# A change to a kernel

A Trainium2 kernel in Tile. Each change is traced through the code before it is run; then its result is given, and at the end why.

## The kernel

This version passes the check below. Parts that the changes do not touch are left out, as marked.

~~~python
from contextlib import ExitStack
import concourse.bass as bass
import concourse.tile as tile
from concourse import mybir
from concourse.bass import ds
from concourse.masks import make_identity
from concourse._compat import with_exitstack
F32 = mybir.dt.float32
I32 = mybir.dt.int32
AF = mybir.ActivationFunctionType
ALU = mybir.AluOpType
AX = mybir.AxisListType
PSUM = bass.MemoryType.PSUM
DRAM = bass.MemoryType.DRAM
P = 128
D = 128
GT = 8
GE = GT * P
W = 128
WG = 512
GL = 4
# ... lines 22 to 28 stand in the diff
    batches = []
    n0 = 0
    while n0 < n_nodes:
        nt = min(NB, (n_nodes - n0) // P)
        rows = P if nt else n_nodes - n0
        nt = max(nt, 1)
        batches.append((n0, rows, nt))
        n0 += rows * nt
    return batches
def last_groups(n_nodes, n_edges):
    ng = -(-n_edges // GE)
    ends = [n0 + rows * nt for n0, rows, nt in batches_of(n_nodes)]
    return [min(ng - 1, -(-(end * n_edges // n_nodes + SLACK) // GE)) for end in ends]
def starts_needed(n_nodes, n_edges):
    ng = -(-n_edges // GE)
    need = [0] * ng
    for (n0, rows, nt), e in zip(batches_of(n_nodes), last_groups(n_nodes, n_edges)):
        for g in range(e + 1, ng):
            need[g] = n0 + rows * nt
    return need
@with_exitstack
def kernel_body(
    ctx: ExitStack,
    tc: tile.TileContext,
    n_edges: int,
    x: bass.AP,
    src_t: bass.AP,
    dst_t: bass.AP,
    ef_t: bass.AP,
    need: bass.AP,
    w_rel_t: bass.AP,
    w_root_t: bass.AP,
    b_rel: bass.AP,
    we1: bass.AP,
    be1: bass.AP,
    we2: bass.AP,
    be2: bass.AP,
    wn1: bass.AP,
    bn1: bass.AP,
    wn2: bass.AP,
    bn2: bass.AP,
    out: bass.AP,
):
    nc = tc.nc
    N = x.shape[0]
    EF = ef_t.shape[0]
    NT = src_t.shape[1]
    NG = NT // GT
    NW = -(-N // WG)
    assert NG <= 512 and N + W <= NW * WG
    batches = batches_of(N)
    ready = last_groups(N, n_edges)
    NBT = len(batches)
    def rows_of(ap, n0, rows, nt):
        return ap[n0 : n0 + rows * nt, :].rearrange("(t p) d -> p t d", p=rows)
    def all_rows(t, rows, nt):
        return t.unsqueeze(1).to_broadcast([P, NB, D])[:rows, :nt, :]
    const = ctx.enter_context(tc.tile_pool(name="const", bufs=1))
    dram = ctx.enter_context(tc.tile_pool(name="dram", bufs=1, space=DRAM))
    def single(shape, name, dtype=F32):
        return const.tile(shape, dtype, name=name)
    h0_d = dram.tile([N, D], F32, name="h0_d")
    h1_d = dram.tile([N, D], F32, name="h1_d")
    agg = single([P, NW * WG], "agg")
    keep = single([P, -(-N // P), D], "keep")
    src_sb = single([P, NT], "src_sb", I32)
    rel = single([P, NG, GT], "rel")
    base_i = single([1, NG], "base_i", I32)
    bad_i = single([1, 1], "bad_i", I32)
    w_root_sb, w_rel_sb = single([D, D], "w_root_sb"), single([D, D], "w_rel_sb")
    we1_sb, we2_sb = single([EF, D], "we1_sb"), single([D, D], "we2_sb")
    wn1_sb, wn2_sb = single([D, D], "wn1_sb"), single([D, D], "wn2_sb")
    be1_sb, bn1_sb = single([D, 1], "be1_sb"), single([D, 1], "bn1_sb")
    be2_sb = single([P, D], "be2_sb")
    b_rel_r, bn2_r = single([1, NB, D], "b_rel_r"), single([1, NB, D], "bn2_r")
    ident, iota = single([P, P], "ident"), single([P, WG], "iota")
    eps, ones_c, ones_r = single([P, 1], "eps"), single([P, 1], "ones_c"), single([1, P], "ones_r")
    with (
        tc.tile_pool(name="fast", bufs=1) as fp,
        tc.tile_pool(name="fast_ps", bufs=1, space=PSUM) as pp,
# ... lines 109 to 142 stand in the diff
            if sem not in sems:
                sems[sem], counts[sem] = tc.alloc_semaphore(f"s_{sem}"), 0
            ins.then_inc(sems[sem], by)
            counts[sem] += by
            return sem, counts[sem]
        def at(engine, *needs):
            best = {}
            for need_ in needs:
                if need_ is not None:
                    best[need_[0]] = max(best.get(need_[0], 0), need_[1])
            for sem, n in best.items():
# ... lines 154 to 201 stand in the diff
            at(V, inc(ins, "dve"))
            for t in range(n):
                ins = V.bn_aggr(mv_[:rows, t, :], st_[:rows, t, :])
            at(A, inc(ins, "dve"))
            ins = A.activation(sd_[:rows, :n], mv_[:rows, :n, 1], AF.Sqrt, bias=eps[:rows])
            return inc(ins, "act")
        def scales(n, rows, mv_, sd_, rs_, nm_, deviations):
            at(V, deviations)
            ins = V.reciprocal(rs_[:rows, :n], sd_[:rows, :n])
            at(V, inc(ins, "dve"))
            ins = V.scalar_tensor_tensor(
                nm_[:rows, :n], mv_[:rows, :n, 0], -1.0, rs_[:rows, :n], op0=ALU.mult, op1=ALU.mult
            )
            return inc(ins, "dve")
        def normalized(h, xr, n, rows, rs_, nm_):
            for t in range(n):
                ins = A.activation(
                    h[:rows, t, :], xr[:rows, t, :], AF.Relu,
# ... lines 220 to 342 stand in the diff
        def node_keep(b):
            n0, rows, nt = batches[b]
            t0 = n0 // P
            at(V, done["h1", b])
            ins = V.tensor_add(keep[:rows, t0 : t0 + nt, :], op[:rows, :nt, :], h1[b % 2][:rows, :nt, :])
            done["keep", b] = inc(ins, "dve")
        def node_hidden(b):
# ... lines 350 to 358 stand in the diff
            t0 = n0 // P
            at(T, done["hid2", b])
            T.matmul(op[:rows, :nt, :], ones_r[:, :rows], bn2_r[:, :nt, :], start=True, stop=False)
            for t in range(nt):
                ins = T.matmul(
                    op[:rows, t, :], hid2[0][:, t * rows : (t + 1) * rows], wn2_sb,
# ... lines 365 to 376 stand in the diff
            ins = S.dma_start(out=dst_i, in_=dst_t.rearrange("p (g t) -> p g t", t=GT))
            done["dst"] = inc(ins, "dst", 16)
            if first < NT:
                ins = S.dma_start(out=src_sb[:, first:], in_=src_t[:, first:])
            done["src", 1] = inc(ins, "src1", 16) if first < NT else done["src", 0]
            done["need"] = inc(S.dma_start(out=need_f, in_=need), "need", 16)
            for t, ap_ in (
                (w_root_sb, w_root_t), (w_rel_sb, w_rel_t), (we1_sb, we1), (we2_sb, we2),
                (wn1_sb, wn1), (wn2_sb, wn2), (be1_sb, be1), (bn1_sb, bn1),
                (be2_sb, be2.to_broadcast([P, D])),
                (b_rel_r, b_rel.unsqueeze(1).to_broadcast([1, NB, D])),
                (bn2_r, bn2.unsqueeze(1).to_broadcast([1, NB, D])),
            ):
                done["const"] = inc(A.dma_start(out=t, in_=ap_), "const", 16)
            ins = G.iota(
                iota, pattern=[[1, WG]], base=0, channel_multiplier=0,
                allow_small_or_imprecise_dtypes=True,
            )
            done["iota"] = inc(ins, "pool")
            at(G, inc(G.memset(ident, 0.0), "pool"))
            ins = G.affine_select(
                out=ident, in_=ident, compare_op=ALU.not_equal, fill=1.0, base=0,
                pattern=[[-1, P]], channel_multiplier=1,
            )
            done["ident"] = inc(ins, "pool")
            V.memset(eps, EPS)
            V.memset(ones_c, 1.0)
            done["ones"] = inc(V.memset(ones_r, 1.0), "dve")
            at(A, done["ones"])
            at(V, done["iota"])
            V.tensor_copy(io, iota[:, :W])
            at(V, done["dst"])
            V.tensor_copy(base_i, dst_i[0:1, :, 0])
            ins = V.tensor_copy(base_f, dst_i[0:1, :, 0])
            at(T, inc(ins, "dve"), done["ones"])
            ins = T.matmul(b4[:, :NG], ones_r, base_f, start=True, stop=True)
            base_ps = inc(ins, "pe")
            at(V, base_ps)
            ins = V.tensor_sub(rel, dst_i, b4[:, :NG].unsqueeze(2).to_broadcast([P, NG, GT]))
            done["rel"] = inc(ins, "dve")
            done["agg"] = inc(V.memset(agg, 0.0), "dve")
            def check_a():
                room = keep.rearrange("p t d -> p (t d)")[:, : NT].rearrange("p (g t) -> p g t", t=GT)
                at(V, done["rel"], done["need"])
                ins = V.tensor_scalar(room, rel, 0.0, None, op0=ALU.is_ge)
                at(V, inc(ins, "dve"))
                ins = V.scalar_tensor_tensor(room, rel, float(W), room, op0=ALU.is_lt, op1=ALU.mult)
                at(V, inc(ins, "dve"))
                V.tensor_reduce(inside_n, room, AX.XY, ALU.add)
                ins = V.tensor_tensor(count, base_f, need_f, ALU.is_lt)
                at(V, inc(ins, "dve"))
                ins = V.tensor_reduce(total[:, 1:2], count, AX.X, ALU.add)
                at(T, inc(ins, "dve"))
                ins = T.matmul(b4[0:1, :1], ones_c, inside_n, start=True, stop=True)
                done["inside"] = inc(ins, "pe")
            def check_b():
                at(V, done["inside"])
                ins = V.tensor_scalar(total[:, 0:1], b4[0:1, :1], -1.0, float(n_edges), op0=ALU.mult, op1=ALU.add)
# ... lines 435 to 497 stand in the diff
        tc.tile_pool(name="slow_ps", bufs=1, space=PSUM) as pp,
    ):
        def norm_relu(xt, rows, nt):
            st = sp.tile([P, NB, 6], F32, name="st")
            mv = sp.tile([P, NB, 2], F32, name="mv")
            for t in range(nt):
                nc.vector.bn_stats(st[:rows, t, :], xt[:rows, t, :])
                nc.vector.bn_aggr(mv[:rows, t, :], st[:rows, t, :])
            sd = sp.tile([P, NB], F32, name="sd")
            nc.scalar.activation(sd[:rows, :nt], mv[:rows, :nt, 1], AF.Sqrt, bias=eps[:rows])
            rs = sp.tile([P, NB], F32, name="rs")
            nc.vector.reciprocal(rs[:rows, :nt], sd[:rows, :nt])
            nm = sp.tile([P, NB], F32, name="nm")
            nc.vector.scalar_tensor_tensor(
                nm[:rows, :nt], mv[:rows, :nt, 0], -1.0, rs[:rows, :nt], op0=ALU.mult, op1=ALU.mult
            )
            h = sp.tile([P, NB, D], F32, name="h")
            for t in range(nt):
                nc.scalar.activation(
                    h[:rows, t, :], xt[:rows, t, :], AF.Relu,
                    bias=nm[:rows, t : t + 1], scale=rs[:rows, t : t + 1],
                )
            return h
        def all_edges(h_d, weighted):
            nc.vector.memset(agg, 0.0)
            with tc.For_i(0, NG, 1) as g:
                idx = sp.tile([P, GT], I32, name="idx")
                nc.sync.dma_start(out=idx, in_=src_t[:, ds(g * GT, GT)])
                to_i = sp.tile([P, GT], I32, name="to_i")
                nc.sync.dma_start(out=to_i, in_=dst_t[:, ds(g * GT, GT)])
                to = sp.tile([P, GT], F32, name="to")
                nc.vector.tensor_copy(to, to_i)
                hs = sp.tile([P, GT, D], F32, name="hs")
                for t in range(GT):
                    nc.gpsimd.indirect_dma_start(
                        out=hs[:, t, :], out_offset=None, in_=h_d,
                        in_offset=bass.IndirectOffsetOnAxis(ap=idx[:, t : t + 1], axis=0),
                    )
                if weighted:
                    ef = sp.tile([EF, GE], F32, name="ef")
                    nc.sync.dma_start(out=ef, in_=ef_t[:, ds(g * GE, GE)])
                    for c in range(0, GT, NB):
                        hp = pp.tile([P, NB * P], F32, name="hp")
                        nc.tensor.matmul(
                            hp, we1_sb, ef[:, c * P : (c + NB) * P], start=True, stop=True
                        )
                        hid = sp.tile([P, NB * P], F32, name="hid")
                        nc.scalar.activation(hid, hp, AF.Silu, bias=be1_sb)
                        wp = pp.tile([P, NB, D], F32, name="wp")
                        for t in range(NB):
                            nc.tensor.matmul(
                                wp[:, t, :], hid[:, t * P : (t + 1) * P], we2_sb,
                                start=True, stop=True,
                            )
                        msg = sp.tile([P, NB, D], F32, name="msg")
                        nc.vector.tensor_add(msg, wp, all_rows(be2_sb, P, NB))
                        nc.vector.tensor_mul(hs[:, c : c + NB, :], msg, hs[:, c : c + NB, :])
                for w in range(NW):
                    off = sp.tile([P, GT], F32, name="off")
                    nc.vector.tensor_scalar_add(off, to, float(-w * WG))
                    oh = sp.tile([P, GT, WG], F32, name="oh")
                    nc.vector.tensor_tensor(
                        oh,
                        iota.unsqueeze(1).to_broadcast([P, GT, WG]),
                        off.unsqueeze(2).to_broadcast([P, GT, WG]),
                        ALU.is_equal,
                    )
                    ap = pp.tile([P, WG], F32, name="ap")
                    for t in range(GT):
                        nc.tensor.matmul(
                            ap, hs[:, t, :], oh[:, t, :], start=(t == 0), stop=(t == GT - 1)
                        )
                    part = agg[:, w * WG : (w + 1) * WG]
                    nc.vector.tensor_add(part, part, ap)
        bad = nc.values_load(bad_i[0:1, 0:1], min_val=0, max_val=NT * P + NG)
        with tc.If(bad > 0):
            for n0, rows, nt in batches:
                xt = sp.tile([P, NB, D], F32, name="xt")
                nc.sync.dma_start(out=xt[:rows, :nt, :], in_=rows_of(x, n0, rows, nt))
                h = norm_relu(xt, rows, nt)
                nc.sync.dma_start(out=rows_of(h0_d, n0, rows, nt), in_=h[:rows, :nt, :])
                tp = pp.tile([P, NB, P], F32, name="tp")
                for t in range(nt):
                    nc.tensor.transpose(tp[:, t, :rows], h[:rows, t, :], ident[:rows, :rows])
                hT = sp.tile([P, NB, P], F32, name="hT")
                nc.scalar.copy(hT[:, :nt, :rows], tp[:, :nt, :rows])
                rp = pp.tile([P, NB, D], F32, name="rp")
                nc.tensor.matmul(
                    rp[:rows, :nt, :], ones_r[:, :rows], b_rel_r[:, :nt, :], start=True, stop=False
                )
                for t in range(nt):
                    nc.tensor.matmul(
                        rp[:rows, t, :], hT[:, t, :rows], w_root_sb, start=False, stop=(t == nt - 1)
                    )
                nc.vector.tensor_add(
                    keep[:rows, n0 // P : n0 // P + nt, :], rp[:rows, :nt, :], xt[:rows, :nt, :]
                )
            all_edges(h0_d, False)
            for n0, rows, nt in batches:
                op = pp.tile([P, NB, D], F32, name="op")
                for t in range(nt):
                    s = n0 + t * rows
                    nc.tensor.matmul(
                        op[:rows, t, :], agg[:, s : s + rows], w_rel_sb, start=True, stop=True
                    )
                kt = keep[:rows, n0 // P : n0 // P + nt, :]
                nc.vector.tensor_add(kt, op[:rows, :nt, :], kt)
                h = norm_relu(keep[:, n0 // P : n0 // P + nt, :], rows, nt)
                nc.sync.dma_start(out=rows_of(h1_d, n0, rows, nt), in_=h[:rows, :nt, :])
                nc.vector.tensor_add(kt, kt, h[:rows, :nt, :])
            all_edges(h1_d, True)
            for n0, rows, nt in batches:
                m = rows * nt
                hp = pp.tile([P, NB * P], F32, name="hp")
                nc.tensor.matmul(hp[:, :m], wn1_sb, agg[:, n0 : n0 + m], start=True, stop=True)
                hid = sp.tile([P, NB * P], F32, name="hid")
                nc.scalar.activation(hid[:, :m], hp[:, :m], AF.Silu, bias=bn1_sb)
                op = pp.tile([P, NB, D], F32, name="op")
                nc.tensor.matmul(
                    op[:rows, :nt, :], ones_r[:, :rows], bn2_r[:, :nt, :], start=True, stop=False
                )
                for t in range(nt):
                    nc.tensor.matmul(
                        op[:rows, t, :], hid[:, t * rows : (t + 1) * rows], wn2_sb,
                        start=False, stop=(t == nt - 1),
                    )
                ot = sp.tile([P, NB, D], F32, name="ot")
                nc.vector.tensor_add(
                    ot[:rows, :nt, :], op[:rows, :nt, :], keep[:rows, n0 // P : n0 // P + nt, :]
                )
                nc.sync.dma_start(out=rows_of(out, n0, rows, nt), in_=ot[:rows, :nt, :])
def kernel(**inputs):
# ... lines 630 to 633 left out
    n_edges = a["src"].shape[0]
    pad = -n_edges % GE
    def by_tile(v, fill):
        return np.pad(v, (0, pad), constant_values=fill).reshape(-1, P).T
    arrays = {
        "x": a["x"],
        "src_t": by_tile(a["src"], 0),
        "dst_t": by_tile(a["dst"], -1),
        "ef_t": np.pad(a["edge_attr_50"].T, ((0, 0), (0, pad))),
        "need": np.array([starts_needed(a["x"].shape[0], n_edges)], np.float32),
        "w_rel_t": a["L0_gnn_W_rel"].T,
        "w_root_t": a["L0_gnn_W_root"].T,
# ... lines 646 to 657 left out
    args = [
        nc.dram_tensor(k, v.shape, mybir.dt.from_np(v.dtype), kind="ExternalInput").ap()
        for k, v in arrays.items()
    ]
    args.append(nc.dram_tensor("out_x", a["x"].shape, F32, kind="ExternalOutput").ap())
    with tile.TileContext(nc) as tc:
        kernel_body(tc, n_edges, *args)
    r = run_bass_kernel_spmd(nc, [arrays], core_ids=[0])
    return r.results[0]["out_x"]
~~~

## The check

Each version is built for the chip and then run in the instruction-level simulator with its race detector on. The run must end, and the outputs must be finite and agree with the reference within bounds. A version can fail by a data race, a semaphore race, a deadlock, NaN or inf, wrong values, a read of memory that it has not written, or a refusal by the build. The simulator fills memory that was never written with NaN and refuses most reads of bytes that still belong to an earlier tile. Tile gives a tile its slot at its first write; tiles of one tag take their slots in the order in which the code first writes them, while other ready work may be reordered; a deadlock over slots is found when the kernel is built. The race detector takes semaphore waits and drains, with what follows from them, as order. Queue order serves between TensorE's matmuls and transposes, except in the row-tile case below; on another engine it does not order a compute instruction's write after an earlier compute instruction's read, whatever the distance. It also counts as data races, when nothing orders them, two engines on one PSUM bank and 32-partition quadrant, reads included; two matmuls from different row tiles of one tiling mode into one bank and quadrant; and two Pool instructions in which different Q7 cores both read or both write the same 16 partitions, the cores being counted from each operand's start partition. A wait on an engine's compute instruction covers its earlier compute instructions. Most reads of SBUF or PSUM bytes last written under another tensor's name are refused, padding included.

## Change 1, to the kernel above

~~~diff
--- before.py
+++ after.py
@@ -22,7 +22,8 @@
 NB = 4
 HB = 6
 OB = 3
-EB = 2
+EG = 2
+FG = 16
 SLACK = 3 * GE // 2
 EPS = 1e-5
 def batches_of(n_nodes):
@@ -109,34 +110,34 @@
     ):
         def many(n, shape, name, dtype=F32):
             return [fp.tile(shape, dtype, name=f"{name}{i}") for i in range(n)]
-        dst_i, = many(1, [P, NG, GT], "dst_i", I32)
         base_f, need_f, count = (many(1, [1, NG], n)[0] for n in ("base_f", "need_f", "count"))
         inside_n, = many(1, [P, 1], "inside_n")
         total, = many(1, [1, 2], "total")
         hs = many(HB, [P, GT, D], "hs")
         oh = many(OB, [P, GT, W], "oh")
-        ef = many(EB, [EF, GE], "ef")
-        hid = many(2, [P, NB * P], "hid")
+        ef = many(2, [P, EG * GE], "ef")
+        dst_i = ef[1][:, :NT].bitcast(I32).rearrange("p (g t) -> p g t", t=GT)
+        hid = many(2, [P, GT * P], "hid")
         st, mv = many(2, [P, NB, 6], "st"), many(2, [P, NB, 2], "mv")
         sd, rs, nm = many(2, [P, NB], "sd"), many(2, [P, NB], "rs"), many(2, [P, NB], "nm")
-        stn, = many(1, [P, NB, 6], "stn")
-        mvn, = many(1, [P, NB, 2], "mvn")
-        sdn, rsn, nmn = (many(1, [P, NB], n)[0] for n in ("sdn", "rsn", "nmn"))
+        stn, mvn = many(2, [P, NB, 6], "stn"), many(2, [P, NB, 2], "mvn")
+        sdn, rsn, nmn = (many(2, [P, NB], n) for n in ("sdn", "rsn", "nmn"))
         xt = many(3, [P, NB, D], "xt")
-        h0 = many(1, [P, NB, D], "h0")
-        hT = many(3, [P, NB, P], "hT")
-        h1 = many(2, [P, NB, D], "h1")
+        hT = many(1, [P, NB, P], "hT")
+        h0 = many(3, [P, NB, D], "h0")
+        h1 = h0[:2]
         hid2 = many(1, [P, NB * P], "hid2")
-        ot = many(2, [P, NB, D], "ot")
-        io_b, ap0, ap1, b3, b4, b5, b6, b7 = (
-            pp.tile([P, WG], F32, name=f"bank{i}") for i in range(8)
-        )
+        ot = xt
+        assert NT <= EG * GE
+        io_b, ap0, ap1, b3 = (pp.tile([P, WG], F32, name=f"bank{i}") for i in range(4))
+        hp_b, wp_b = (pp.tile([P, 2 * WG], F32, name=f"pair{i}") for i in range(2))
         io, ap = io_b[:, :W], [ap0[:, :W], ap1[:, :W]]
-        wp = [b.rearrange("p (t d) -> p t d", d=D) for b in (b3, b4)]
-        tp = b3.rearrange("p (t d) -> p t d", d=P)
-        op = b5.rearrange("p (t d) -> p t d", d=D)
-        hp = [b6, b7]
-        AB, WB = len(ap), len(wp)
+        op = b3.rearrange("p (t d) -> p t d", d=D)
+        wp = wp_b.rearrange("p (t d) -> p t d", d=D)
+        tp = wp_b[:, :WG].rearrange("p (t d) -> p t d", d=P)
+        rp = wp_b[:, WG:].rearrange("p (t d) -> p t d", d=D)
+        b4 = hp_b[:, :WG]
+        AB = len(ap)
         V, A, T, G, S = nc.vector, nc.scalar, nc.tensor, nc.gpsimd, nc.sync
         sems, counts, seen, done = {}, {}, {}, {}
         def inc(ins, sem, by=1):
@@ -154,48 +155,34 @@
                 if n > seen.get((engine.engine, sem), 0):
                     seen[engine.engine, sem] = n
                     engine.wait_ge(sems[sem], n)
-        halves = []
-        tiles_of, last = {}, {}
-        for g in range(NG):
-            for c in range(2):
-                n = max(0, min(NB, -(-(n_edges - g * GE) // P) - c * NB))
-                tiles_of[g, c] = n
-                if n:
-                    last[g] = c
-                    halves.append((g, c))
-        place = {k: i for i, k in enumerate(halves)}
+        tiles_of = [min(GT, -(-(n_edges - g * GE) // P)) for g in range(NG)]
         def fetch(layer, g):
-            for t in range(GT):
-                c = t // NB
-                if t - c * NB >= tiles_of[g, c]:
-                    continue
-                if t == 0:
-                    k = layer * NG + g
-                    at(G, done["src", 0 if g < 8 else 1], done.get(("ap", k - HB)))
-                    if layer:
-                        at(G, *(done["h1 out", b] for b in range(max(0, NBT - 2), NBT)))
+            k = layer * NG + g
+            at(G, done["src", 0 if g < 8 else 1], done.get(("ap", k - HB)))
+            if layer:
+                at(G, *(done["h1 out", b] for b in range(max(0, NBT - 2), NBT)))
+            elif g >= FG:
+                at(G, *(done["h0 out", b] for b in range(max(0, NBT - 3), NBT)))
+            for t in range(tiles_of[g]):
                 ins = G.indirect_dma_start(
-                    out=hs[(layer * NG + g) % HB][:, t, :], out_offset=None,
-                    in_=h1_d if layer else x,
+                    out=hs[k % HB][:, t, :], out_offset=None,
+                    in_=h1_d if layer else x if g < FG else h0_d,
                     in_offset=bass.IndirectOffsetOnAxis(
                         ap=src_sb[:, g * GT + t : g * GT + t + 1], axis=0
                     ),
                 )
-                done["hs", layer, g, c] = inc(ins, f"hs{(layer * NG + g) % HB}_{c}", 16)
-        def rows_in(layer, g):
-            return hs[(layer * NG + g) % HB]
+                done["hs", k] = inc(ins, f"hs{k % HB}", 16)
         def compare(layer, g):
-            n = tiles_of[g, 0] + tiles_of[g, 1]
+            n = tiles_of[g]
             k = layer * NG + g
             at(V, done.get(("ap", k - OB)), done["rel"])
-            ins = V.tensor_tensor(
+            return V.tensor_tensor(
                 oh[k % OB][:, :n, :],
                 io.unsqueeze(1).to_broadcast([P, n, W]),
                 rel[:, g, :n].unsqueeze(2).to_broadcast([P, n, W]),
                 ALU.is_equal,
             )
-            done["oh", k] = inc(ins, "dve")
-        def stats(layer, xr, n, rows, st_, mv_, sd_, free):
+        def stats(xr, n, rows, st_, mv_, sd_, free):
             at(V, *free)
             for t in range(n):
                 ins = V.bn_stats(st_[:rows, t, :], xr[:rows, t, :])
@@ -220,123 +207,139 @@
                     bias=nm_[:rows, t : t + 1], scale=rs_[:rows, t : t + 1],
                 )
             return inc(ins, "act")
-        def norm_a(i):
-            g, c = halves[i]
-            xr = rows_in(0, g)[:, c * NB : (c + 1) * NB, :]
-            b = i % 2
-            done["sd", i] = stats(
-                0, xr, tiles_of[g, c], P, st[b], mv[b], sd[b],
-                (done["hs", 0, g, c], done.get(("h", i - 2))),
-            )
-        def norm_b(i):
-            g, c = halves[i]
-            xr = rows_in(0, g)[:, c * NB : (c + 1) * NB, :]
-            b, n = i % 2, tiles_of[g, c]
-            at(A, scales(n, P, mv[b], sd[b], rs[b], nm[b], done["sd", i]))
-            done["h", i] = normalized(xr, xr, n, P, rs[b], nm[b])
+        def norm(g):
+            for c in range(0, tiles_of[g], NB):
+                n = min(NB, tiles_of[g] - c)
+                xr = hs[g % HB][:, c : c + NB, :]
+                b = c // NB
+                dev = stats(xr, n, P, st[b], mv[b], sd[b], (done["hs", g], done.get(("h", b))))
+                at(A, scales(n, P, mv[b], sd[b], rs[b], nm[b], dev))
+                done["h", b] = normalized(xr, xr, n, P, rs[b], nm[b])
+            done["h of", g] = done["h", b]
         def load(g):
-            n = (tiles_of[g, 0] + tiles_of[g, 1]) * P
-            if g >= EB:
-                at(S, done["hp", place[g - EB, last[g - EB]]])
-            ins = S.dma_start(out=ef[g % EB][:, :n], in_=ef_t[:, g * GE : g * GE + n])
-            done["ef", g] = inc(ins, f"ef{g % EB}", 16)
-        def hidden(i):
-            g, c = halves[i]
-            n = tiles_of[g, c] * P
-            at(T, done["ef", g], done.get(("hid", i - 2)), done["const"])
-            ins = T.matmul(
-                hp[i % 2][:, :n], we1_sb, ef[g % EB][:, c * NB * P : c * NB * P + n],
-                start=True, stop=True,
-            )
-            done["hp", i] = inc(ins, "pe")
-            at(A, done["hp", i], done.get(("wp", i - 2)))
-            ins = A.activation(hid[i % 2][:, :n], hp[i % 2][:, :n], AF.Silu, bias=be1_sb)
-            done["hid", i] = inc(ins, "act")
-            if c == last[g] and g + EB < NG:
-                load(g + EB)
-        def weigh(i):
-            g, c = halves[i]
-            n = tiles_of[g, c]
-            at(T, done["hid", i], done.get(("msg", i - WB)), done["hT free"])
+            n = min(EG, NG - g)
+            e = ef[g // EG % 2]
+            at(S, done.get(("hp", g - EG - 1)))
+            ins = S.dma_start(
+                out=e[:EF, : n * GE].rearrange("f (g e) -> g f e", e=GE),
+                in_=ef_t[:, g * GE : (g + n) * GE].rearrange("f (g e) -> g f e", e=GE),
+            )
+            done["ef", g // EG] = inc(ins, f"ef{g // EG % 2}", 16)
+        def hidden(g):
+            n = tiles_of[g] * P
+            if g % EG == 0:
+                load(g)
+            at(T, done["ef", g // EG], done.get(("hid", g - 1)), done["const"])
+            e = ef[g // EG % 2][:EF, g % EG * GE : (g % EG + 1) * GE]
+            for c in range(0, n, WG):
+                m = min(WG, n - c)
+                ins = T.matmul(hp_b[:, c : c + m], we1_sb, e[:, c : c + m], start=True, stop=True)
+            done["hp", g] = inc(ins, "pe")
+            at(A, done["hp", g], done.get(("wp", g - 2)))
+            ins = A.activation(hid[g % 2][:, :n], hp_b[:, :n], AF.Silu, bias=be1_sb)
+            done["hid", g] = inc(ins, "act")
+        def weigh(g):
+            n = tiles_of[g]
+            at(T, done["hid", g], done.get(("msg", g - 1)), done["keep", NBT - 1])
             for t in range(n):
                 ins = T.matmul(
-                    wp[i % WB][:, t, :], hid[i % 2][:, t * P : (t + 1) * P], we2_sb,
-                    start=True, stop=True,
-                )
-            done["wp", i] = inc(ins, "pe")
-            w = wp[i % WB][:, :n, :]
-            h = rows_in(1, g)[:, c * NB : c * NB + n, :]
-            at(V, done["wp", i])
-            ins = V.tensor_add(w, w, all_rows(be2_sb, P, n))
-            at(V, inc(ins, "dve"), done["hs", 1, g, c])
-            done["msg", i] = inc(V.tensor_mul(h, w, h), "dve")
-        def scatter(layer, i):
-            g, c = halves[i]
+                    wp[:, t, :], hid[g % 2][:, t * P : (t + 1) * P], we2_sb, start=True, stop=True
+                )
+            done["wp", g] = inc(ins, "pe")
+            compare(1, g)
+            at(V, done["wp", g])
+            w, h = wp[:, :n, :], hs[(NG + g) % HB][:, :n, :]
+            ins = V.tensor_add(w, w, be2_sb.unsqueeze(1).to_broadcast([P, n, D]))
+            at(V, inc(ins, "dve"), done["hs", NG + g])
+            done["msg", g] = inc(V.tensor_mul(h, w, h), "dve")
+        def scatter(layer, g):
             k = layer * NG + g
-            at(T, done["msg", i] if layer else done["h", i], done["oh", k], done.get(("add", k - AB)))
-            for t in range(tiles_of[g, c]):
+            if layer:
+                at(T, done["msg", g])
+            else:
+                at(T, done["h of", g] if g < FG else done["hs", k], done["oh", k])
+            at(T, done.get(("add", k - AB)))
+            for t in range(tiles_of[g]):
                 ins = T.matmul(
-                    ap[k % AB], rows_in(layer, g)[:, c * NB + t, :], oh[k % OB][:, c * NB + t, :],
-                    start=(c == 0 and t == 0), stop=(c == last[g] and t == tiles_of[g, c] - 1),
-                )
-            if c == last[g]:
-                done["ap", k] = inc(ins, "pe")
+                    ap[k % AB], hs[k % HB][:, t, :], oh[k % OB][:, t, :],
+                    start=(t == 0), stop=(t == tiles_of[g] - 1),
+                )
+            done["ap", k] = inc(ins, "pe")
         firsts = {}
         def add(layer, g):
             k = layer * NG + g
             if g % GL == 0:
-                _, firsts[k // 1] = nc.values_load_multi_w_load_instructions(
+                _, firsts[k] = nc.values_load_multi_w_load_instructions(
                     base_i[0:1, g : min(g + GL, NG)],
                     engines=[mybir.EngineType.DVE], min_val=0, max_val=N - 1,
                 )
             at(V, done["ap", k], done.get(("add", k - 1)), done["agg"])
             window = agg[:, ds(firsts[k - g % GL][g % GL], W)]
             done["add", k] = inc(V.tensor_add(window, window, ap[k % AB]), "dve")
+            return done["add", k]
         def node_load(b):
             n0, rows, nt = batches[b]
-            at(S, done.get(("x1", b - 3)))
+            at(S, done.get(("kept", b - 3)))
             ins = S.dma_start(out=xt[b % 3][:rows, :nt, :], in_=rows_of(x, n0, rows, nt))
             done["xt", b] = inc(ins, f"xt{b % 3}", 16)
         def node_root(b):
             n0, rows, nt = batches[b]
-            xr = xt[b % 3]
-            dev = stats(0, xr, nt, rows, stn, mvn, sdn, (done["xt", b], done.get("nodes act")))
-            at(A, scales(nt, rows, mvn, sdn, rsn, nmn, dev), done.get(("tp", b - 1)))
-            at(T, normalized(h0[0], xr, nt, rows, rsn, nmn), done.get(("hT", b - 1)), done["ident"])
+            t0 = n0 // P
+            xr, h = xt[b % 3], h0[b % 3]
+            dev = stats(xr, nt, rows, stn[0], mvn[0], sdn[0], (done["xt", b], done.get("h0")))
+            at(A, scales(nt, rows, mvn[0], sdn[0], rsn[0], nmn[0], dev))
+            at(A, done.get(("h0 out", b - 3)), done.get(("tp", b - 3)))
+            done["h0"] = normalized(h, xr, nt, rows, rsn[0], nmn[0])
+            at(S, done["h0"])
+            ins = S.dma_start(out=rows_of(h0_d, n0, rows, nt), in_=h[:rows, :nt, :])
+            done["h0 out", b] = inc(ins, f"h0out{b % 3}", 16)
+            at(T, done["h0"], done.get(("hT", b - 1)), done["ident"])
             for t in range(nt):
-                ins = T.transpose(tp[:, t, :rows], h0[0][:rows, t, :], ident[:rows, :rows])
+                ins = T.transpose(tp[:, t, :rows], h[:rows, t, :], ident[:rows, :rows])
             done["tp", b] = inc(ins, "pe")
-            at(A, done["tp", b], done.get(("op", b - 3)))
-            done["hT", b] = inc(A.copy(hT[b % 3][:, :nt, :rows], tp[:, :nt, :rows]), "act")
-            done["nodes act"] = done["hT", b]
+        def node_root_b(b):
+            n0, rows, nt = batches[b]
+            t0 = n0 // P
+            at(A, done["tp", b], done.get(("rp", b - 1)))
+            done["hT", b] = inc(A.copy(hT[0][:, :nt, :rows], tp[:, :nt, :rows]), "act")
+            at(T, done["hT", b], done.get(("kept", b - 1)), done["const"], done["ones"], done["checked"])
+            T.matmul(
+                rp[:rows, :nt, :], ones_r[:, :rows], b_rel_r[:, :nt, :], start=True, stop=False
+            )
+            for t in range(nt):
+                ins = T.matmul(
+                    rp[:rows, t, :], hT[0][:, t, :rows], w_root_sb, start=False, stop=(t == nt - 1)
+                )
+            done["rp", b] = inc(ins, "pe")
+        def node_root_c(b):
+            n0, rows, nt = batches[b]
+            t0 = n0 // P
+            at(V, done["rp", b])
+            ins = V.tensor_add(
+                keep[:rows, t0 : t0 + nt, :], rp[:rows, :nt, :], xt[b % 3][:rows, :nt, :]
+            )
+            done["kept", b] = inc(ins, "dve")
         def node_sum(b):
             n0, rows, nt = batches[b]
-            at(T, done["hT", b], done["add", ready[b]], done.get(("keep", b - 1)), done["const"], done["ones"])
-            T.matmul(
-                op[:rows, :nt, :], ones_r[:, :rows], b_rel_r[:, :nt, :], start=True, stop=False
-            )
+            t0 = n0 // P
+            at(T, done["add", ready[b]], done.get(("keep", b - 1)), done["const"])
             for t in range(nt):
                 s = n0 + t * rows
-                T.matmul(op[:rows, t, :], agg[:, s : s + rows], w_rel_sb, start=False, stop=False)
-                ins = T.matmul(
-                    op[:rows, t, :], hT[b % 3][:, t, :rows], w_root_sb, start=False, stop=(t == nt - 1)
-                )
+                ins = T.matmul(op[:rows, t, :], agg[:, s : s + rows], w_rel_sb, start=True, stop=True)
             done["op", b] = inc(ins, "pe")
-            at(V, done["op", b])
+            at(V, done["op", b], done["kept", b])
             o = op[:rows, :nt, :]
-            ins = V.tensor_add(o, o, xt[b % 3][:rows, :nt, :])
-            done["x1", b] = inc(ins, "dve")
+            ins = V.tensor_add(o, o, keep[:rows, t0 : t0 + nt, :])
             done["dev", b] = stats(
-                0, op, nt, rows, stn, mvn, sdn, (done["x1", b], done.get("nodes act"))
+                op, nt, rows, stn[1], mvn[1], sdn[1], (inc(ins, "dve"), done.get(("h1", b - 1)))
             )
             ins = V.memset(agg[:, n0 : n0 + rows * nt], 0.0)
             done["agg"] = inc(ins, "dve")
         def node_norm(b):
             n0, rows, nt = batches[b]
-            at(A, scales(nt, rows, mvn, sdn, rsn, nmn, done["dev", b]), done.get(("h1 out", b - 2)),
+            at(A, scales(nt, rows, mvn[1], sdn[1], rsn[1], nmn[1], done["dev", b]), done.get(("h1 out", b - 2)),
                done.get(("keep", b - 2)))
-            done["h1", b] = normalized(h1[b % 2], op, nt, rows, rsn, nmn)
-            done["nodes act"] = done["h1", b]
+            done["h1", b] = normalized(h1[b % 2], op, nt, rows, rsn[1], nmn[1])
             at(S, done["h1", b])
             ins = S.dma_start(out=rows_of(h1_d, n0, rows, nt), in_=h1[b % 2][:rows, :nt, :])
             done["h1 out", b] = inc(ins, f"h1out{b % 2}", 16)
@@ -350,9 +353,9 @@
             n0, rows, nt = batches[b]
             m = rows * nt
             at(T, done["add", NG + ready[b]], done.get(("ot", b - 1)), done["keep", NBT - 1])
-            ins = T.matmul(b5[:, :m], wn1_sb, agg[:, n0 : n0 + m], start=True, stop=True)
+            ins = T.matmul(b3[:, :m], wn1_sb, agg[:, n0 : n0 + m], start=True, stop=True)
             at(A, inc(ins, "pe"), done.get(("out mm", b - 1)))
-            ins = A.activation(hid2[0][:, :m], b5[:, :m], AF.Silu, bias=bn1_sb)
+            ins = A.activation(hid2[0][:, :m], b3[:, :m], AF.Silu, bias=bn1_sb)
             done["hid2", b] = inc(ins, "act")
         def node_out(b):
             n0, rows, nt = batches[b]
@@ -365,12 +368,12 @@
                     start=False, stop=(t == nt - 1),
                 )
             done["out mm", b] = inc(ins, "pe")
-            at(V, done["out mm", b], done.get(("out", b - 2)))
-            o = ot[b % 2][:rows, :nt, :]
+            at(V, done["out mm", b], done.get(("out", b - 3)))
+            o = ot[b % 3][:rows, :nt, :]
             ins = V.tensor_add(o, op[:rows, :nt, :], keep[:rows, t0 : t0 + nt, :])
             done["ot", b] = inc(ins, "dve")
             at(S, done["ot", b])
-            done["out", b] = inc(S.dma_start(out=rows_of(out, n0, rows, nt), in_=o), f"out{b % 2}", 16)
+            done["out", b] = inc(S.dma_start(out=rows_of(out, n0, rows, nt), in_=o), f"out{b % 3}", 16)
         with tc.tile_critical():
             first = min(8, NG) * GT
             done["src", 0] = inc(S.dma_start(out=src_sb[:, :first], in_=src_t[:, :first]), "src0", 16)
@@ -435,63 +438,59 @@
                 at(V, inc(ins, "dve"))
                 ins = V.tensor_add(total[:, 0:1], total[:, 0:1], total[:, 1:2])
                 at(V, inc(ins, "dve"))
-                done["hT free"] = inc(V.tensor_copy(bad_i, total[:, 0:1]), "dve")
+                done["checked"] = inc(V.tensor_copy(bad_i, total[:, 0:1]), "dve")
             beside = {0: {}, 1: {}}
-            def plan(layer, i, what):
-                beside[layer].setdefault(min(max(i, 0), len(halves)), []).append(what)
-            plan(0, 4, check_a)
-            plan(0, 6, check_b)
-            before = len(halves)
-            roots = []
-            for b in reversed(range(NBT)):
-                before = min(2 * ready[b] - 4, before - 4)
-                roots.append((b, before))
-            for b, i in reversed(roots):
-                plan(0, i - 6, lambda b=b: node_load(b))
-                plan(0, i, lambda b=b: node_root(b))
+            def plan(layer, g, what):
+                beside[layer].setdefault(min(max(g, 0), NG), []).append(what)
+            plan(0, 0, check_a)
+            plan(0, 0, check_b)
             for b in range(NBT):
-                i = place.get((ready[b] + 1, 0), len(halves)) + 1
-                plan(0, i, lambda b=b: node_sum(b))
-                plan(0, i + 1, lambda b=b: node_norm(b))
-                plan(0, i + 2, lambda b=b: node_keep(b))
-                plan(1, i, lambda b=b: node_hidden(b))
-                plan(1, i + 1, lambda b=b: node_out(b))
+                plan(0, b // 2, lambda b=b: node_root(b))
+                plan(0, b // 2, lambda b=b: node_load(b + 3) if b + 3 < NBT else None)
+                plan(0, b // 2, lambda b=b: node_root_b(b))
+                plan(0, b // 2, lambda b=b: node_root_c(b))
+            for b in range(NBT):
+                for layer, parts in ((0, (node_sum, node_norm, node_keep)), (1, (node_hidden, node_out))):
+                    for j, part in enumerate(parts):
+                        plan(layer, ready[b] + 2 + j, lambda b=b, part=part: part(b))
+            for b in range(min(3, NBT)):
+                node_load(b)
             for layer in range(2):
-                k = layer * NG
-                for g in range(min(HB, NG)):
-                    fetch(layer, g)
-                for g in range(min(OB - 1, NG)):
-                    compare(layer, g)
-                if layer:
-                    for i in range(min(3, len(halves))):
-                        hidden(i)
-                        if i < 2:
-                            weigh(i)
-                for i, (g, c) in enumerate(halves):
+                fetch(layer, 0)
+                if not layer:
+                    done["oh", 0] = inc(compare(0, 0), "dve")
+                else:
+                    for g in range(min(2, NG)):
+                        hidden(g)
+                    weigh(0)
+                for g in range(NG):
+                    k = layer * NG + g
+                    if g + 1 < NG:
+                        fetch(layer, g + 1)
                     if not layer:
-                        norm_a(i)
-                    if c == 0 and g + OB - 1 < NG:
-                        compare(layer, g + OB - 1)
-                    if c == (0 if not layer else last[g]) and g:
-                        add(layer, g - 1)
-                    if not layer:
-                        norm_b(i)
-                    elif i + 3 < len(halves):
-                        hidden(i + 3)
-                    scatter(layer, i)
-                    if layer and i + 2 < len(halves):
-                        weigh(i + 2)
-                    if c == last[g] and g + HB < NG:
-                        fetch(layer, g + HB)
-                    for what in beside[layer].get(i, ()):
+                        if g + 1 < NG:
+                            ins = compare(0, g + 1)
+                        if g:
+                            done["oh", k + 1] = add(0, g - 1)
+                        elif g + 1 < NG:
+                            done["oh", k + 1] = inc(ins, "dve")
+                        if g < FG:
+                            norm(g)
+                        scatter(0, g)
+                    else:
+                        if g:
+                            add(1, g - 1)
+                        if g + 2 < NG:
+                            hidden(g + 2)
+                        scatter(1, g)
+                        if g + 1 < NG:
+                            weigh(g + 1)
+                    for what in beside[layer].get(g, ()):
                         what()
-                    if not layer and i == len(halves) - 8:
-                        for g_ in range(min(EB, NG)):
-                            load(g_)
                 add(layer, NG - 1)
-                for what in beside[layer].get(len(halves), ()):
+                for what in beside[layer].get(NG, ()):
                     what()
-            for b in range(max(0, NBT - 2), NBT):
+            for b in range(max(0, NBT - 3), NBT):
                 at(S, done["out", b])
     with (
         tc.tile_pool(name="slow", bufs=1) as sp,
~~~

### Trace

1. The diff, in order.
   - Constants: `EB` goes; `EG = 2`, `FG = 16` come.
   - Buffers: `ef` becomes two [P, 2048] tiles and `dst_i` a bitcast view of `ef[1]`. `hid` widens; `stn`, `mvn`, `sdn`, `rsn`, `nmn` come in twos. `h1 = h0[:2]`, `ot = xt`. PSUM has four single banks and two pairs; `tp` and `rp` are the two banks of `wp_b`, and `b4` is the first bank of `hp_b`.
   - `fetch`: semaphores `hs0..5`, source `h0_d` from group 16.
   - - `norm`, `hidden`, `weigh`, `scatter`: whole groups instead of halves; `load`: up to `EG` groups in one DMA instead of one.
   - Node work: `node_load` waits for `kept`; `node_root` also stores `h0_d`; `node_root_b` fills `rp`; `node_root_c` fills `keep`; `node_sum` reads `keep`.
   - Schedule: new `plan` lists and a new main loop.

2. PSUM. Four [P, 512] fp32 tiles take 4 banks and two [P, 1024] tiles take 4 more, which makes 8. Each matmul in `hidden` covers at most 512 columns, from column 0 or 512, so it stays in one bank. `tp` and `rp` lie in different banks, so a transpose does not meet the VectorE read of `rp`. The geometry closes.

3. `dst_i` in `ef[1]`. Its DMA fills `ef[1][:, :NT]`, and VectorE reads it for `base_i`, `base_f` and `rel`. The next writer is `load(2)`, where `done.get(("hp", -1))` is None. Is that a race? `load` now runs only in layer 1. Before it, S has waited for `done["h1", b]`, an ACT activation that follows VectorE work issued after `rel`, and a wait on an engine's compute instruction covers its earlier compute instructions. For `load(4)` the wait is `hp` 1, the last reader of `ef[0]`. This closes.

4. `fetch`. For k = 0 the semaphore `hs0` rises by 16 for each of 8 tiles, to 128, and `done["hs", 0]` holds the total. k = 6 waits for `ap` 0, which followed the wait for 128. The Trainium skill's page on DMA engines warns about intermediate counts when two transfers share a semaphore; only full totals are awaited here, so that warning is met. From group 16 Pool waits for the last three `h0 out`; each `h0out{b%3}` total includes the earlier stores on that semaphore.

5. `oh`. At g = 0 `compare(0, 1)` is incremented directly. At g = 1 `compare(0, 2)` precedes `add(0, 0)` on VectorE, and `done["oh", 2]` is that add, so the wait covers the compare. In layer 1 `compare(1, g)` precedes `msg`, which `scatter` awaits. OB = 3 with the wait on `ap` k-3 covers reuse. Sound.

6. `check_a` writes its scratch `room` in `keep`. Can `node_root_c(0)` overwrite it early? `node_root_b` makes TensorE wait for `done["checked"]`, and `node_root_c` makes VectorE wait for `rp`. Ordered.

7. Reuse of `xt`, starting from the preamble. `for b in range(min(3, NBT)): node_load(b)` fills `xt[0]`, `xt[1]`, `xt[2]` with batches 0, 1, 2. The plan then appends, for each b at `b // 2`: `node_root(b)`, `node_load(b + 3) if b + 3 < NBT`, `node_root_b(b)`, `node_root_c(b)`. Entries are called in that order.

8. By hand for b = 0. `node_root(0)` reads `xt[0]` with `bn_stats` on VectorE and with the activations into `h0[0]` on ACT, then does `at(S, done["h0"])` and issues the store. Next `node_load(3)` executes `at(S, done.get(("kept", 0)))`. Which line sets `("kept", 0)`? Only `done["kept", b] = inc(ins, "dve")` in `node_root_c(0)`, which is called two entries later. The dictionary has no such key yet, so `get` returns None, and `at` skips it by `if need_ is not None`. No wait is emitted, and `S.dma_start(out=xt[0][...])` loads batch 3 into `xt[0]`.

9. Does any other wait protect batch 0's last reader? That reader is in `node_root_c(0)`: `V.tensor_add(keep[...], rp[...], xt[b % 3][...])`, with b = 0. It waits for `rp`, hence for `hT`, `tp`, `ident`, `const` and `checked`, none of which depends on the new DMA. In the other direction, S has waited for `done["h0"]`, which orders the stats and the normalization before the DMA but not the later add. S gets no VectorE wait on the add. The semaphore `xt0` reaching 32 is awaited only by `node_root(3)`, after this add on VectorE. The add and the DMA write are unordered.

10. Other trips. For b = 1, `node_load(4)` asks for `kept` 1 before it exists, and `xt[1]` has the same fault. In a middle trip b, the request is `kept` b, with `node_root_c(b)` still to come. At the last three batches the lambda loads nothing. The fault needs NBT > 3; the shapes are not printed, but `FG = 16`, the waits on b-3 and the rotation over three buffers point to more than three batches.

11. `h1 = h0[:2]`. `node_norm(0)` writes `h0[0]` on ACT and waits for `scales`, `h1 out` -2 and `keep` -2, the last two None. The latest `h0 out` DMA from `h0[0]` may still be reading. Only a scatter of group 16 or above carries those completions to TensorE, so an early `ready[0]` leaves this write-after-read open too. It depends on the sizes.

12. `ot = xt` in layer 1: VectorE writes `xt[0]` long after `kept`, and reuse waits for `out` b-3. Semaphores `out0..2` are each awaited at the end through the last three batches. Closed.

13. Weighing: the missing `kept` wait comes first, in the first iteration of layer 0, and holds on every schedule with more than three batches. The shared `h0`/`h1` storage is a second, size-dependent race. If the DMA lands early, `keep` would also hold rows of batch 3 for batch 0, but the detector should report the unordered DMA write and VectorE read of `xt[0]` before values are compared. The forecast is a data race.

Verdict before the run: it fails with a data race (chance of passing: 4 in 100).

### Result

The version was refused by the build.

~~~text
ValueError: I-12112: neuron-cc cannot compile the DMA traced at kernel.py:223. Its destination access pattern on ef0_104 is [[1024, 2], [2048, 50], [1, 1024]] ([step, count] in elements, after Bass reshaped it to match the other side), starting at element 0. Dim 0 has a step of 1024, but dim 0 on SB visits partitions, which are 2048 elements apart in this tensor. To stay inside one partition, make that partition dim 0 with a count of 1 and put the steps in later dims, for example tile[p : p + 1, :].rearrange("o (a b) -> o a b", b=...). To visit several partitions, step a multiple of 2048 elements, or issue one DMA for each step of dim 0.
  line 664, in kernel: r = run_bass_kernel_spmd(nc, [arrays], core_ids=[0])
~~~

## Trying a fix

The trace passed over this fault in `load`. The message's destination on `ef0_104` is `e[:EF, : n * GE].rearrange("f (g e) -> g f e", e=GE)`: the group leads, count 2, step 1024; the 50 partitions, 2048 elements apart, come second. Dim 0 must visit partitions. The change's two-group rearrange set this off. Both sides hold adjacent columns, so a plain [EF, n * GE] slice still loads both groups in one DMA; splitting it is unnecessary. No other printed DMA puts groups before SBUF partitions.

The refusal hid two open orders. Steps 8 and 9: `node_load(b + 3)` must follow `node_root_c(b)`, which sets `kept`. Step 11: `node_norm` overwrites `h0` storage, so ACT must await the final `h0 out` stores. Both are mended here too.

~~~diff
--- before.py
+++ after.py
@@ -222,6 +222,6 @@
             at(S, done.get(("hp", g - EG - 1)))
             ins = S.dma_start(
-                out=e[:EF, : n * GE].rearrange("f (g e) -> g f e", e=GE),
-                in_=ef_t[:, g * GE : (g + n) * GE].rearrange("f (g e) -> g f e", e=GE),
+                out=e[:EF, : n * GE],
+                in_=ef_t[:, g * GE : (g + n) * GE],
             )
             done["ef", g // EG] = inc(ins, f"ef{g // EG % 2}", 16)
@@ -340,4 +340,5 @@
             at(A, scales(nt, rows, mvn[1], sdn[1], rsn[1], nmn[1], done["dev", b]), done.get(("h1 out", b - 2)),
                done.get(("keep", b - 2)))
+            at(A, *(done.get(("h0 out", j)) for j in range(max(0, NBT - 3), NBT)))
             done["h1", b] = normalized(h1[b % 2], op, nt, rows, rsn[1], nmn[1])
             at(S, done["h1", b])
@@ -447,7 +448,7 @@
             for b in range(NBT):
                 plan(0, b // 2, lambda b=b: node_root(b))
-                plan(0, b // 2, lambda b=b: node_load(b + 3) if b + 3 < NBT else None)
                 plan(0, b // 2, lambda b=b: node_root_b(b))
                 plan(0, b // 2, lambda b=b: node_root_c(b))
+                plan(0, b // 2, lambda b=b: node_load(b + 3) if b + 3 < NBT else None)
             for b in range(NBT):
                 for layer, parts in ((0, (node_sum, node_norm, node_keep)), (1, (node_hidden, node_out))):
~~~

The edge load now has partitions in dim 0 and one run of up to 2048 elements, so that refusal should go. `kept` exists when the next load into the same `xt` is issued, and ACT waits for the stores from `h0`. These waits name earlier work, so no cycle appears. The remaining risk is size: `node_norm(0)` must come after all `node_root` calls, and batches must not share `op` too closely. A pass is likelier than not. Chance of passing: 77 in 100.

The patched version passed the check.

The run confirms that the refusal is gone and that the version passes, in the simulator and not on a chip. The slice cures it: same bytes, still one DMA. The two orders were not tested alone, so their hunks are not proven. Whether ACT needs a wait of its own for the `h0 out` stores depends on the sizes, as step 11 says. The wait also covers `h0[2]`, which `h1` never reuses.

## Why change 1 failed

Dim 0 of an SBUF-side DMA pattern must step whole partition rows, unless its count is 1. The message states it, and the Trainium skill's page on DMA engines gives the ground: the DGE takes the partition from dim 0 only. That page says that a pattern whose later dim steps partitions builds and then mis-addresses, except for a plain transposed form that the compiler rejects; here the build refused. Before the change `load` wrote `ef[g % EB][:, :n]`, with partitions leading, which kept the rule.

On a chip. The build refuses this version, so no program exists and nothing reaches a chip.

The trace in hindsight. Step 3 went wrong by omission. It visited `load` for its waits ("where `done.get(("hp", -1))` is None") and did not expand the access pattern of its `dma_start`; step 2 checked only PSUM shapes. Step 13 also ranked a race first, although a refusal by the build precedes any race detection.

Steps 7 to 10 follow from the code, given more than three batches. The failing version was never run, so no run showed either race.

To carry over. When a change adds a `rearrange` to the SBUF side of a DMA, write out its [step, count] list before tracing waits. Check that dim 0 steps whole partition rows or has a count of 1, and that no later dim steps to another partition, save in a destination walked through a DGE shape register.
